# A change to a kernel

A Trainium2 kernel in raw Bass. Each change is traced through the code before it is run; then its result is given, and at the end why.

## The inputs

From the reference program:

~~~python
kernel_name = 'mk_sandwich_d1_jaxref_r4_2e3101'
~~~

The reference program's inputs, by name, type and shape:

~~~text
L0_attn_x: float32 [2, 1024, 1024]
L0_attn_Wq: float32 [1024, 1024]
L0_attn_Wk: float32 [256, 1024]
L0_attn_Wv: float32 [256, 1024]
L0_attn_Wo: float32 [1024, 1024]
L0_ffn_gate_Wq: int32 [2752, 512]
L0_ffn_up_Wq: int32 [2752, 512]
L0_ffn_down_Wq: int32 [1024, 1376]
L0_ffn_gate_scale: float32 [2752, 16]
L0_ffn_gate_zero: float32 [2752, 16]
L0_ffn_up_scale: float32 [2752, 16]
L0_ffn_up_zero: float32 [2752, 16]
L0_ffn_down_scale: float32 [1024, 43]
L0_ffn_down_zero: float32 [1024, 43]
~~~

## The kernel

This version passes the check below. Parts that the changes do not touch are left out, as marked.

~~~python
import numpy as np
import concourse.bass as bass
from concourse import mybir
from contextlib import ExitStack
F32 = mybir.dt.float32
F16 = mybir.dt.float16
BF16 = mybir.dt.bfloat16
I32 = mybir.dt.int32
ACT = mybir.ActivationFunctionType
ALU = mybir.AluOpType
AX = mybir.AxisListType
P = 128
BATCH, T, E = 2, 1024, 1024
TOK = BATCH * T
NT = TOK // P
NC = E // P
HEADS, KVH, DH = 32, 8, 32
GQ = HEADS // KVH
UT = T // P
QW = GQ * P
HALF = DH // 2
GW = 2 * P
NPAIR = HEADS // 8 + 1
TB = 512
NTB = TOK // TB
INTER = 2752
GROUPS, GROUP_I = INTER // 256, 256
LASTW = (INTER - GROUPS * GROUP_I) // 2
EPS = 1e-5
XS = 1024.0
FS = 512.0
QS = 2.0 ** -24
MS = 2.0 ** 15
HS = 2.0 ** -45
SV, SK, SQ, SO, SG, SU, SD = 0, 1, 2, 6, 7, 8, 9
NSCALE = 10
REGION = 7 * UT * NC * P
MASKED = -3.0e38
def wait(eng, sem, value):
    if isinstance(value, int) and value <= 0:
        return
    eng.wait_ge(sem, value)
def apart(eng, sem):
    eng.sem_inc(sem, 1)
def loop(eng, first, last, body):
    body(first)
    if last - first > 1:
        with eng.Fori(first + 1, last) as r:
# ... lines 49 to 69 stand in the diff
        ones = sb("ones", [P, P], F32)
        top = sb("top", [P, 16], F32)
        spread4 = sb("spread4", [P, 4], F32)
        ebits = sb("ebits", [P, 16], I32)
        tmp1 = sb("tmp1", [P, 8], F32)
        tmp2 = sb("tmp2", [P, 3], F32)
# ... lines 76 to 80 left out
        XP = ps("xp", [P, NC, P], F32)
        VP = [ps(f"vp{i}", [P, TB], F32) for i in range(2)]
# ... lines 83 to 86 left out
        const_ok = sem("const_ok")
        stats, var_ok, std_ok, rstd_ok, xn_ok = (sem(n) for n in ("stats", "var_ok", "std_ok", "rstd_ok", "xn_ok"))
        tr_ok, hi_ok, lo_ok = sem("tr_ok"), sem("hi_ok"), sem("lo_ok")
        w_max, w_row, w_top, w_all = (sem(n) for n in ("w_max", "w_row", "w_top", "w_all"))
        chain, sc_ok = sem("chain"), sem("sc_ok")
        w_hi, w_scaled, lo_dve, lo_pool = sem("w_hi"), sem("w_scaled"), sem("lo_dve"), sem("lo_pool")
# ... lines 93 to 103 stand in the diff
        def gathered(g):
            return PR[1][1] if g < N_EARLY else VP[0]
# ... lines 106 to 111 left out
        def _(sp):
# ... lines 113 to 148 left out
            for k, t, j in pairs():
                if k < 2:
                    load_w(k + 4)
                elif k < 6:
                    load_w(k + 4)
# ... lines 154 to 166 stand in the diff
            nc.gpsimd.memset(K.ident[:], 0.0).then_inc(const_ok, 1)
            nc.gpsimd.memset(K.identb[:], 0.0).then_inc(const_ok, 1)
            nc.gpsimd.memset(K.maskb[:], 0.0).then_inc(const_ok, 1)
            pool.wait_ge(const_ok, 4)
            for m in (ident32, K.ident, K.identb):
                nc.gpsimd.affine_select(out=m[:], in_=m[:], compare_op=ALU.not_equal, fill=1.0, base=0,
                                        pattern=[[-1, P]], channel_multiplier=1).then_inc(const_ok, 1)
# ... lines 174 to 179 stand in the diff
                                        whl[g][:, 0, :, :], ALU.subtract).then_inc(lo_pool, 1)
            low(1)
# ... lines 182 to 189 stand in the diff
                nc.gpsimd.tensor_tensor(rhl[:, k % 2, :, 1, :], ra[:, k % 2, :, :], rhl[:, k % 2, :, 0, :],
                                        ALU.subtract).then_inc(r_lo, 1)
        @block.vector
        def _(dve):
            links = [0]
            def link(ins):
                links[0] += 1
                ins.then_inc(chain, 1)
                dve.wait_ge(chain, links[0])
# ... lines 199 to 231 left out
            def scales(a, b, g):
                dve.wait_ge(w_all, g + 1)
                link(nc.vector.tensor_scalar(ebits[:, a:b], gathered(g)[:, P:P + b - a].bitcast(I32), 0x7F800000, None,
                                             ALU.bitwise_and))
                link(nc.vector.tensor_scalar(ebits[:, a:b], ebits[:, a:b], float(27 << 23), None, ALU.max))
                nc.vector.tensor_scalar(K.sc[:, a:b].bitcast(I32), ebits[:, a:b], -1.0, float(268 << 23),
                                        ALU.mult, ALU.add).then_inc(sc_ok, 1)
                link(nc.vector.tensor_scalar(K.inv[:, a:b].bitcast(I32), ebits[:, a:b], float(14 << 23), None,
                                             ALU.subtract))
# ... lines 241 to 245 left out
            def rotate(k, t):
                if k == 0:
                    dve.wait_ge(tab_in, 16)
# ... lines 249 to 257 stand in the diff
                nc.vector.scalar_tensor_tensor(zab[:], zs[:, 1, :], -1.0, zs[:, 1, :], ALU.mult, ALU.max)\
                    .then_inc(z_step, 1)
# ... lines 260 to 262 left out
                dve.wait_ge(z_step, 2 * m + 2)
                nc.vector.tensor_reduce(own[:, SG + m:SG + m + 1], zab[:], AX.X, ALU.max, apply_absolute_value=True)\
# ... lines 265 to 270 stand in the diff
            greatest(0)
            normalise(1)
# ... lines 273 to 289 left out
            for k, t, j in pairs():
# ... lines 291 to 295 left out
                if n is not None:
                    normalise(n)
# ... lines 298 to 303 stand in the diff
                if k in FFN_AT:
                    ffn_bound(FFN_AT.index(k))
                if k == FFN_AT[2]:
                    dve.wait_ge(w_max, N_GROUPS + N_WO)
# ... lines 308 to 327 stand in the diff
                k = n % 2
                act.wait_ge(var_ok, n + 1)
                wait(act, rstd_ok, n - 1)
                nc.scalar.activation(sd[:, k:k + 1], ve[:, k:k + 1], ACT.Sqrt, scale=XS ** -2).then_inc(std_ok, 1)
# ... lines 332 to 334 left out
            def weight_high(g):
                act.wait_ge(sc_ok, g + 1)
                raw = wraw[:, g % 2, :].rearrange("p (c n) -> p c n", c=NC)
                nc.scalar.activation(whl[g][:, 0, :, :], raw, ACT.Copy, scale=K.sc[:, g:g + 1]).then_inc(w_hi, 1)
                if g >= 1:
                    act.wait_ge(w_hi, g + 1)
                    nc.scalar.activation(raw, raw, ACT.Copy, scale=K.sc[:, g:g + 1]).then_inc(w_scaled, 1)
            def values(n):
# ... lines 343 to 349 stand in the diff
            deviation(1)
            high(0)
# ... lines 352 to 363 left out
            for k, t, j in pairs():
                n = next_tile(k)
                if n is not None:
# ... lines 367 to 372 stand in the diff
                if j == 4 and t + 1 < NTB:
                    for n in range(4 * t + 4, 4 * t + 8):
                        values(n)
        @block.tensor
        def _(pe):
            pe.wait_ge(const_ok, 9)
            def gather(g):
# ... lines 380 to 386 left out
                src = own[:, g:g + 1] if g < N_GROUPS else own[:, SO:SD + 1]
# ... lines 388 to 396 left out
            def transposes(n):
                pe.wait_ge(xn_ok, n + 1)
                wait(pe, lo_ok, n)
                for c in range(NC):
                    last = nc.tensor.transpose(XP[:, c, :], xin[:, n % 3, c * P:(c + 1) * P], ident32[:])
                last.then_inc(tr_ok, 1)
            def values(n):
# ... lines 404 to 407 left out
                for c in range(NC):
                    for a, b in ((0, 0), (0, 1), (1, 0)):
                        last = nc.tensor.matmul(VP[n % 2][:, 0:GW], K.xT[:, a, c, n * P:(n + 1) * P], whl[0][:, b, c, :],
                                                start=(c == 0 and a == b), stop=(c == NC - 1 and a == 1))
                last.then_inc(v_mm, 1)
            def project(k, t, j):
                if t == 0:
                    wait_group(pe, j + 1)
                if k == 1:
# ... lines 417 to 424 stand in the diff
                                                    start=(c == 0 and a == b), stop=(c == NC - 1 and a == 1))
                last.then_inc(p_mm, 1)
# ... lines 427 to 440 left out
            for k, t, j in pairs():
# ... lines 442 to 451 left out
                if k + 3 < N_GROUPS:
                    broadcast(k + 3)
# ... lines 454 to 494 stand in the diff
        cu = K.work[:, RING * QW:RING * QW + 2 * T].rearrange("p (b n) -> p b n", b=2)
# ... lines 496 to 516 stand in the diff
            u, q = divmod(g, NQ)
            return u - 4 if q == 3 and 4 <= u < 4 + NC else None
        def bank_ended(g):
            return [(u, tile_of(s) // 2) for _, u, s in blocks_of(g)
                    if s + 1 == base(tile_of(s) + 1) and tile_of(s) % 2 == 1]
        @block.sync
# ... lines 523 to 541 stand in the diff
                for h in range(GQ):
                    sp.dma_start(den32[h * 32:(h + 1) * 32, :], den[h * DH:h * DH + 1, :]).then_inc(d_flat, 16)
            def spread(u):
                sp.wait_ge(d_inv, u + 1)
                sp.dma_start(K.den_dram[u].rearrange("(p n) -> p n", p=P), rden32[:]).then_inc(d_dram, 16)
                sp.wait_ge(d_dram, (u + 1) * 16)
                wait(sp, norm_ok, u)
# ... lines 549 to 560 stand in the diff
                        load(u + 2)
                    spread(u - 1)
                if u + 1 < UNITS:
                    rows(u + 1)
# ... lines 565 to 593 stand in the diff
                first, final = s == base(l) and l % 2 == 0, s == base(l + 1) - 1 and l % 2 == 1
# ... lines 595 to 604 stand in the diff
                                                p32[:, G % RING, h * P:(h + 1) * P],
                                                start=(first and x == 0), stop=(final and x == 1),
                                                skip_group_check=True)
# ... lines 608 to 624 stand in the diff
                    rows(maxed, min((g + MAX_LEAD) * QB + HB, UNITS * BB))
                for i in range(HB, QB):
                    if st:
                        scores(*st[i])
# ... lines 629 to 647 stand in the diff
                wait(act, norm_ok, u - 1)
                nc.scalar.activation(cu[:, u % 2, a * 2 * P:(a + 1) * 2 * P],
                                     AV[bank % 2][:, 0, :, :].rearrange("p t n -> p (t n)"), ACT.Copy).then_inc(cu_ok, 1)
                wait(act, d_flat, u * 64)
                nc.scalar.activation(den[:, a * 2 * P:(a + 1) * 2 * P],
                                     AV[bank % 2][:, 1, :, :].rearrange("p t n -> p (t n)"), ACT.Copy).then_inc(den_ok, 1)
# ... lines 654 to 672 stand in the diff
                    act.wait_ge(wo_in, 16)
                    wait(act, wo_lo, c)
                    nc.scalar.activation(K.wohl[:, c, 0, :], K.wo_raw[:, c, :], ACT.Copy, scale=K.sc[:, SO:SO + 1])\
# ... lines 676 to 715 stand in the diff
                    nc.vector.scalar_tensor_tensor(K.wohl[:, c, 1, :], K.wo_raw[:, c, :], K.sc[:, SO:SO + 1],
# ... lines 717 to 726 stand in the diff
                nc.gpsimd.affine_select(out=d, in_=d, compare_op=ALU.is_ge, fill=0.0, base=0,
                                        pattern=[[0, GQ], [1, P]], channel_multiplier=-1).then_inc(mask_done, 1)
            def normalise(u):
                pool.wait_ge(d_in, (u + 1) * 64)
                pool.wait_ge(cu_ok, (u + 1) * 4)
                nc.gpsimd.tensor_tensor(cu[:, u % 2, :], cu[:, u % 2, :], rden[:], ALU.mult).then_inc(norm_ok, 1)
            def low(u):
# ... lines 734 to 747 stand in the diff
FACTOR = (0, 2, 1, 3, 6, 5, 4)
BANK = (0, 1, 2, 0, 1, 3, 2)
OPENS = (0, 1, 2, 5)
ITEMS = (1, 3, 0, 2)
# ... lines 752 to 755 left out
N_E = 2 * CHUNKS
D_RING = 4
def phase_tail(nc, K, x, x1_dram, gu_q, gu_sz, down_q, down_sz, h_dram, out):
    with ExitStack() as ctx:
        sb = lambda n, s, d: ctx.enter_context(nc.sbuf_tensor("d_" + n, s, d))
        ps = lambda n, s, d: ctx.enter_context(nc.psum_tensor("d_" + n, s, d))
        sem = lambda n: ctx.enter_context(nc.semaphore("d_" + n))
        xin = sb("xin", [P, 2, E], F32)
        x1 = sb("x1", [P, 2, E], F32)
        zn = sb("zn", [P, 2, E], F32)
        sums = K.sums
# ... lines 767 to 774 left out
        const_ok = sem("const_ok")
# ... lines 776 to 795 left out
        wos, held = K.wos[:].rearrange("p c n -> p (c n)"), K.held[:].bitcast(F16)
# ... lines 797 to 805 left out
        scales = lambda ap: ap.bitcast(F32).rearrange("p (j n) -> p j n", j=4)
# ... lines 807 to 817 left out
        PLACES = (((0, 7, chunks(wc0[:])), (7, 9, chunks(kb(x1_flat, 4, 8))), (9, 16, chunks(kb(held, 0, 14))),
# ... lines 819 to 837 left out
        PS = ps("ps", [P, 8, TB], F32)
        bank = lambda e, j: PS[:, e % 2 * 4 + BANK[j], :]
        Y = [PS[:, 2 * i:2 * i + 2, :].rearrange("p h n -> p (h n)") for i in range(2)]
        ZT = [PS[:, 4 + 2 * i:6 + 2 * i, :].rearrange("p h n -> p (h n)").rearrange("p (c q) -> p c q", c=NC) for i in range(2)]
        D = [PS[:, 2 * i:2 * i + 2, :].rearrange("p h n -> p (h n)") for i in range(4)]
# ... lines 843 to 860 left out
        def _(sp):
            def load(i):
                wait(sp, x1_ok, i - 1)
                sp.dma_start(xin[:, i % 2, :], xv[tile_at(i)]).then_inc(x_in[i % 2], 16)
# ... lines 865 to 958 left out
            for i in range(NT):
# ... lines 960 to 964 left out
                sp.wait_ge(*((o_ok, i + 1) if i < NT - 1 else (o_last, 1)))
# ... lines 966 to 968 left out
            for k in range(2):
# ... lines 970 to 977 stand in the diff
                    j0 = c % 4 * 2 * P + c // 4
                    last = nc.tensor.transpose(ZT[i % 2][:, c, :], zn[:, i % 2, j0:j0 + 2 * P - 1:2], ident32[:])
                last.then_inc(zt_mm, 1)
# ... lines 981 to 1552 left out
def build(nc, x, wqkv, wo, szs, gu_q, gu_sz, down_q, down_sz, tables, q_dram, k_dram, den_dram, x1_dram, h_dram, out):
    K = Shared()
    K.q_dram, K.k_dram, K.den_dram = q_dram, k_dram, den_dram
    with ExitStack() as ctx:
        sb = lambda n, s, d: ctx.enter_context(nc.sbuf_tensor(n, s, d))
        K.ident = sb("ident", [P, P], F16)
        K.identb = sb("identb", [P, P], BF16)
        K.sc = sb("sc", [P, 16], F32)
        K.inv = sb("inv", [P, 16], F32)
        K.k_score = sb("k_score", [P, 4], F32)
        K.sc_gu = sb("sc_gu", [P, 2], F32)
        K.k_att, K.k_y, K.k_gate, K.k_h = (sb(n, [P, 1], F32) for n in ("k_att", "k_y", "k_gate", "k_h"))
        region = sb("region", [P, REGION], F16)
        K.xT = region[:, 0:2 * NC * TOK].rearrange("p (x c n) -> p x c n", x=2, c=NC)
        K.weights = region[:, 2 * NC * TOK:].rearrange("p (g x c n) -> p g x c n", g=N_GROUPS, x=2, c=NC)
        K.work = region[:, 0:REGION - 2 * NC * TOK].bitcast(F32)
# ... lines 1569 to 1585 stand in the diff
    wavelen = (f(2.0 * np.pi) / inv).astype(f)
    scaled = np.where(wavelen > f(2048), inv / f(32.0), inv).astype(f)
    smooth = ((f(2048) / wavelen - f(1.0)) / f(3.0)).astype(f)
    smoothed = ((f(1.0) - smooth) * scaled / f(32.0) + smooth * scaled).astype(f)
    scaled = np.where(~(wavelen < 2048) & ~(wavelen > 512), smoothed, scaled).astype(f)
# ... lines 1591 to 1597 stand in the diff
                for x in range(2)]
    q = [np.concatenate(halves(range(8 * j, 8 * j + 8))) for j in range(HEADS // 8)]
# ... lines 1600 to 1603 left out
def kernel(**inputs):
# ... lines 1605 to 1610 left out
    wo = a["attn_Wo"].T.reshape(NC, P, E).transpose(1, 0, 2).reshape(P, NC * E)
    order = chunked()
    gu_q = np.concatenate([a["ffn_" + m + "_Wq"][i].T for i in order for m in ("gate", "up")], 1)
    gu_sz = np.concatenate([a["ffn_" + m][i].T for i in order
                            for m in ("gate_scale", "gate_zero", "up_scale", "up_zero")], 1)
    down_sz = np.stack([a["ffn_down_scale"].T, a["ffn_down_zero"].T], 1)
# ... lines 1617 to 1627 left out
    inner = lambda n, s, t: nc.dram_tensor(n, s, t, kind="Internal").ap()
    q_dram, k_dram = inner("q_rows", (2, E, TOK), F16), inner("k_rows", (2, KVH * DH, TOK), F16)
    den_dram = inner("den_rows", (UNITS, GQ * T), F32)
    x1 = inner("x1_rows", (TOK, E), F32)
    h_dram = inner("h_rows", (2 * (GROUPS + 1), P, 2, TOK), F16)
# ... lines 1633 to 1638 left out
~~~

## The check

Each version is built for the chip and then run in the instruction-level simulator with its race detector on. The run must end, and the outputs must be finite and agree with the reference within bounds. A version can fail by a data race, a semaphore race, a deadlock, NaN or inf, wrong values, a read of memory that it has not written, or a refusal by the build. The simulator fills memory that was never written with NaN and refuses most reads of bytes that still belong to an earlier tile. The race detector takes semaphore waits and drains, with what follows from them, as order. Queue order serves between TensorE's matmuls and transposes, except in the row-tile case below; on another engine it does not order a compute instruction's write after an earlier compute instruction's read, whatever the distance. It also counts as data races, when nothing orders them, two engines on one PSUM bank and 32-partition quadrant, reads included; two matmuls from different row tiles of one tiling mode into one bank and quadrant; and two Pool instructions in which different Q7 cores both read or both write the same 16 partitions, the cores being counted from each operand's start partition. A wait on an engine's compute instruction covers its earlier compute instructions. Most reads of SBUF or PSUM bytes last written under another tensor's name are refused, padding included.

## Change 1, to the kernel above

~~~diff
--- before.py
+++ after.py
@@ -49,21 +49,97 @@
             body(r)
     body(last)
 N_GROUPS, N_WO, N_EARLY = 6, 4, 3
-FFN_AT, LOAD_Z_AT = (13, 15, 16), (12, 13, 15)
+FFN_AT, LOAD_Z_AT = (4, 9, 14), (3, 8, 13)
+UNITS, BB, QB = 2 * KVH, 36, 6
+HB = QB // 2
+NQ = BB // QB
+NQUADS = UNITS * NQ
+MAX_LEAD = NQ + 2
+EARLY_BLOCKS, BESIDE_BLOCKS = MAX_LEAD * QB, BB
+STORED = 7
+RING, ST_RING, M_RING = 2 * QB, 3, 3
+def base(l):
+    return l * (l + 1) // 2
+def tile_of(s):
+    l = 0
+    while base(l + 1) <= s:
+        l += 1
+    return l
+def key_tile(s):
+    l = tile_of(s)
+    return l if s == base(l) else s - base(l) - 1
+def blocks_of(g):
+    if not 0 <= g < NQUADS:
+        return []
+    return [(g * QB + i, g // NQ, g % NQ * QB + i) for i in range(QB)]
+def unit_maxed(g):
+    u, q = divmod(g + MAX_LEAD, NQ)
+    return u if q == NQ - 1 and 0 <= u < UNITS else None
+def place_of(u):
+    return u // KVH, u % KVH
+def load_unit(sp, K, u):
+    b, r = place_of(u)
+    for row, hl in ((0, 0), (DH, 1), (2 * DH, 0)):
+        src = K.q_dram[hl, r * P:(r + 1) * P, b * T:(b + 1) * T].rearrange("(h d) n -> d h n", h=GQ)
+        sp.dma_start(K.qst[u % 3][row:row + DH, :, :], src).then_inc(K.ld_in[u % 3], 16)
+    for row, hl in ((0, 0), (DH, 0), (2 * DH, 1)):
+        sp.dma_start(K.kst[u % 3][row:row + DH, :], K.k_dram[hl, r * DH:(r + 1) * DH, b * T:(b + 1) * T])\
+            .then_inc(K.ld_in[u % 3], 16)
+def store_rows(sp, K, u):
+    for hl in range(2):
+        sp.dma_start(K.qst[u % 3][96 + hl:97 + hl, :, :], K.mrow[hl * 32:(hl + 1) * 32, :]).then_inc(K.rows_in, 16)
+def multiply_for_max(nc, pe, K, bank, G):
+    u, s = divmod(G, BB)
+    l, kt = tile_of(s), key_tile(s)
+    if s == 0:
+        pe.wait_ge(K.ld_in[u % 3], (u // 3 + 1) * 96)
+    wait(pe, K.m_red, G - M_RING + 1)
+    diagonal = s == base(l)
+    if diagonal:
+        nc.tensor.matmul(bank, K.identb[:], K.maskb[:], start=True, stop=False, skip_group_check=True)
+    for h in range(GQ):
+        last = nc.tensor.matmul(bank[:, h * P:(h + 1) * P], K.qst[u % 3][0:96, h, l * P:(l + 1) * P],
+                                K.kst[u % 3][0:96, kt * P:(kt + 1) * P],
+                                start=not diagonal, stop=True, skip_group_check=True)
+    last.then_inc(K.m_mm, 1)
+def greatest_of_block(nc, dve, K, bank, G):
+    u, s = divmod(G, BB)
+    l = tile_of(s)
+    dve.wait_ge(K.m_mm, G + 1)
+    if s == 0:
+        wait(dve, K.m_all, u)
+    nc.vector.tensor_reduce(K.mpart[:, :, l, s - base(l)], bank.rearrange("p (h c) -> p h c", h=GQ), AX.X, ALU.max)\
+        .then_inc(K.m_red, 1)
+def greatest_of_unit(nc, dve, K, u):
+    dve.wait_ge(K.m_red, (u + 1) * BB)
+    nc.vector.tensor_reduce(K.negm[:], K.mpart[:].rearrange("p h t k -> p (h t) k"), AX.X, ALU.max, negate=True)\
+        .then_inc(K.m_all, 1)
+    dve.wait_ge(K.m_all, u + 1)
+    wait(dve, K.rows_t, u)
+    nc.vector.tensor_scalar(K.maug[:, 0, :], K.negm[:], 1.0 / MS, None, ALU.mult).then_inc(K.maug_hi, 1)
+    dve.wait_ge(K.maug_hi, u + 1)
+    nc.vector.scalar_tensor_tensor(K.maug[:, 1, :], K.negm[:], 1.0 / MS, K.maug[:, 0, :], ALU.mult, ALU.subtract)\
+        .then_inc(K.maug_ok, 1)
+def turn_rows(nc, K, bank):
+    nc.tensor.transpose(bank.bitcast(F16)[0:2 * GQ * UT, 0:P], K.maug[:].rearrange("p x n -> p (x n)"), K.ident[:])\
+        .then_inc(K.rows_t, 1)
+def copy_rows(nc, K, bank):
+    nc.scalar.activation(K.mrow[:], bank.bitcast(F16)[0:2 * GQ * UT, 0:P], ACT.Copy).then_inc(K.rows_out, 1)
 def phase_project(nc, K, x, wqkv, wo, szs, tables):
     with ExitStack() as ctx:
         sb = lambda n, s, d: ctx.enter_context(nc.sbuf_tensor("a_" + n, s, d))
         ps = lambda n, s, d: ctx.enter_context(nc.psum_tensor("a_" + n, s, d))
         sem = lambda n: ctx.enter_context(nc.semaphore("a_" + n))
         whl = [K.weights[:, g, :, :, :] for g in range(N_GROUPS)]
-        wraw = sb("wraw", [P, 2, NC * GW], F32)
-        xin = sb("xin", [P, 3, E], F32)
-        tab = sb("tab", [P, 3, T], F32)
-        ra = sb("ra", [P, 2, 2, TB], F32)
-        rb = sb("rb", [P, 2, 2, TB], F32)
-        rhl = sb("rhl", [P, 2, 2, 2, TB], F16)
+        wraw = K.early[:, 0:2 * NC * GW].rearrange("p (i n) -> p i n", i=2)
+        xin = K.early[:, 2 * NC * GW:].rearrange("p (i n) -> p i n", i=3)
+        spare = K.wos[:].rearrange("p c n -> p (c n)").bitcast(F32)
+        tab = spare[:, 0:2 * T].rearrange("p (x n) -> p x n", x=2)
+        ra, rb = (spare[:, 2 * T + i * 4 * TB:2 * T + (i + 1) * 4 * TB].rearrange("p (k x n) -> p k x n", k=2, x=2)
+                  for i in range(2))
+        rhl = spare[:, 2 * T + 8 * TB:2 * T + 12 * TB].bitcast(F16).rearrange("p (k h x n) -> p k h x n", k=2, h=2, x=2)
         ident32 = sb("ident32", [P, P], F32)
-        zs = sb("zs", [P, 2, 344], F32)
+        zs = spare[:, 2 * T + 12 * TB:2 * T + 12 * TB + 688].rearrange("p (i n) -> p i n", i=2)
         zab = sb("zab", [P, 344], F32)
         wpart = sb("wpart", [P, N_WO], F32)
         own = sb("own", [P, 16], F32)
@@ -93,11 +169,17 @@
         z_step, z_used, rest_max = sem("z_step"), sem("z_used"), sem("rest_max")
         v_mm, v_out = sem("v_mm"), sem("v_out")
         p_mm, r_mul, r_add, r_hi, r_lo = (sem(n) for n in ("p_mm", "r_mul", "r_add", "r_hi", "r_lo"))
-        r_out = [sem("r_out0"), sem("r_out1")]
+        r_out = K.r_out
+        MB = [XP[:, 4 * i:4 * i + 4, :].rearrange("p c q -> p (c q)") for i in range(2)] + [VP[1][:]]
         xv = x.rearrange("(n p) e -> n p e", p=P)
         block = ctx.enter_context(nc.Block())
         def pairs():
             return [(k, k // NPAIR, k % NPAIR) for k in range(NTB * NPAIR)]
+        LAST_PAIR = NTB * NPAIR - 1
+        def beside(k):
+            n = BESIDE_BLOCKS // NPAIR + 1
+            first = (k - (LAST_PAIR + 1 - NPAIR)) * n
+            return range(first, min(first + n, BESIDE_BLOCKS)) if first >= 0 else range(0)
         def next_tile(k):
             t, j = divmod(k, NPAIR)
             return 4 * (t + 1) + j if t + 1 < NTB and j < 4 else None
@@ -154,13 +236,21 @@
                 n = next_tile(k)
                 if n is not None and n + 2 < NT:
                     load_x(n + 2)
+                if k == 10:
+                    for i in range(2):
+                        sp.wait_ge(r_out[i], 64 * ((STORED + 1 - i) // 2))
+                    sp.wait_ge(w_max, N_GROUPS + N_WO)
+                    sp.wait_ge(lo_pool, N_GROUPS - 1)
+                    load_unit(sp, K, 0)
+                    load_unit(sp, K, 1)
+                if k == LAST_PAIR:
+                    sp.wait_ge(K.rows_out, 1)
+                    store_rows(sp, K, 0)
                 store(k, t, j)
                 if k in LOAD_Z_AT:
                     m = LOAD_Z_AT.index(k)
                     load_z(2 * m)
                     load_z(2 * m + 1)
-            for i in range(2):
-                sp.wait_ge(r_out[i], 64 * NTB * NPAIR // 2)
         @block.gpsimd
         def _(pool):
             nc.gpsimd.memset(ident32[:], 0.0).then_inc(const_ok, 1)
@@ -174,6 +264,10 @@
             nc.gpsimd.affine_select(out=K.maskb[:], in_=K.maskb[:], compare_op=ALU.is_ge, fill=MASKED, base=0,
                                     pattern=[[0, GQ], [-1, P]], channel_multiplier=1).then_inc(const_ok, 1)
             nc.gpsimd.memset(ones[:], 1.0).then_inc(const_ok, 1)
+            pool.wait_ge(const_ok, 9)
+            nc.gpsimd.memset(K.kst01[96:98, :, :], MS).then_inc(const_ok, 1)
+            pool.wait_ge(const_ok, 10)
+            nc.gpsimd.memset(K.mpart[:], MASKED).then_inc(const_ok, 1)
             def low(g):
                 pool.wait_ge(w_scaled, g)
                 nc.gpsimd.tensor_tensor(whl[g][:, 1, :, :], wraw[:, g % 2, :].rearrange("p (c n) -> p c n", c=NC),
@@ -182,8 +276,9 @@
             low(2)
             for k, t, j in pairs():
                 pool.wait_ge(r_mul, 2 * k + 2)
-                nc.gpsimd.tensor_tensor(ra[:, k % 2, :, :], ra[:, k % 2, :, :], rb[:, k % 2, :, :], ALU.add)\
-                    .then_inc(r_add, 1)
+                for half, op in ((0, ALU.subtract), (1, ALU.add)):
+                    nc.gpsimd.tensor_tensor(ra[:, k % 2, half, :], ra[:, k % 2, half, :], rb[:, k % 2, 1 - half, :], op)\
+                        .then_inc(r_add, 1)
                 if k + 3 < N_GROUPS:
                     low(k + 3)
                 pool.wait_ge(r_hi, k + 1)
@@ -249,9 +344,9 @@
                 dve.wait_ge(p_mm, k + 1)
                 wait(dve, r_lo, k - 1)
                 t0 = t % 2 * TB
-                for out, half, first in ((ra, 0, 1), (rb, 1, 0)):
+                for out, half in ((ra, 0), (rb, 1)):
                     src = PR[k % 2][half][:, None, :].broadcast_to([P, 2, TB])
-                    nc.vector.tensor_tensor(out[:, k % 2, :, :], src, tab[:, first:first + 2, t0:t0 + TB], ALU.mult)\
+                    nc.vector.tensor_tensor(out[:, k % 2, :, :], src, tab[:, :, t0:t0 + TB], ALU.mult)\
                         .then_inc(r_mul, 1)
             def ffn_bound(m):
                 dve.wait_ge(z_in, 32 * (m + 1))
@@ -265,6 +360,21 @@
                     .then_inc(rest_max, 1)
                 dve.wait_ge(rest_max, m + 1)
                 dve.sem_inc(z_used, 1)
+            def constants():
+                scales(SO, SD + 1, N_GROUPS)
+                root = float(np.sqrt(np.float32(DH)))
+                nc.vector.tensor_scalar(tmp1[:, 0:4], K.inv[:, SQ:SQ + 4], 2.0 ** 14 / root, None, ALU.mult)
+                nc.vector.tensor_scalar(tmp2[:, 0:1], K.inv[:, SK:SK + 1], 2.0 ** 14, None, ALU.mult)
+                nc.vector.tensor_scalar(tmp1[:, 4:5], K.inv[:, SV:SV + 1], 2.0 ** 14, None, ALU.mult)
+                nc.vector.tensor_scalar(tmp1[:, 5:6], K.inv[:, SG:SG + 1], 2.0 ** 17, None, ALU.mult)
+                nc.vector.tensor_scalar(tmp2[:, 1:2], K.inv[:, SU:SU + 1], 2.0 ** 18, None, ALU.mult)
+                nc.vector.tensor_scalar(K.k_gate[:], K.inv[:, SG:SG + 1], 2.0 / FS, None, ALU.mult)
+                nc.vector.tensor_scalar(K.sc_gu[:], K.sc[:, SG:SU + 1], 0.5, None, ALU.mult)
+                link(nc.vector.tensor_scalar(K.k_h[:], K.sc[:, SG:SG + 1], HS * 2.0 * XS / FS, None, ALU.mult))
+                nc.vector.tensor_scalar(K.k_score[:], tmp1[:, 0:4], tmp2[:, 0:1], None, ALU.mult)
+                nc.vector.tensor_tensor(K.k_att[:], tmp1[:, 4:5], K.inv[:, SO:SO + 1], ALU.mult)
+                link(nc.vector.tensor_tensor(K.k_y[:], tmp1[:, 5:6], tmp2[:, 1:2], ALU.mult))
+                link(nc.vector.tensor_tensor(K.k_y[:], K.k_y[:], K.inv[:, SD:SD + 1], ALU.mult))
             statistics(0)
             normalise(0)
             statistics(1)
@@ -298,6 +408,14 @@
                 if k + 3 < N_GROUPS:
                     highest(k + 3)
                     scales(k + 3, k + 4, k + 3)
+                if k == LAST_PAIR:
+                    constants()
+                if k == LAST_PAIR + 1 - NPAIR:
+                    dve.wait_ge(const_ok, 11)
+                for G in beside(k):
+                    greatest_of_block(nc, dve, K, MB[G % M_RING], G)
+                if k == LAST_PAIR:
+                    greatest_of_unit(nc, dve, K, 0)
                 rotate(k, t)
                 if n is not None:
                     low(n)
@@ -308,20 +426,8 @@
                     nc.vector.tensor_reduce(own[:, SO:SO + 1], wpart[:], AX.X, ALU.max).then_inc(rest_max, 1)
                 if k == 17:
                     highest(N_GROUPS)
-            scales(SO, SD + 1, N_GROUPS)
-            root = float(np.sqrt(np.float32(DH)))
-            nc.vector.tensor_scalar(tmp1[:, 0:4], K.inv[:, SQ:SQ + 4], 2.0 ** 14 / root, None, ALU.mult)
-            nc.vector.tensor_scalar(tmp2[:, 0:1], K.inv[:, SK:SK + 1], 2.0 ** 14, None, ALU.mult)
-            nc.vector.tensor_scalar(tmp1[:, 4:5], K.inv[:, SV:SV + 1], 2.0 ** 14, None, ALU.mult)
-            nc.vector.tensor_scalar(tmp1[:, 5:6], K.inv[:, SG:SG + 1], 2.0 ** 17, None, ALU.mult)
-            nc.vector.tensor_scalar(tmp2[:, 1:2], K.inv[:, SU:SU + 1], 2.0 ** 18, None, ALU.mult)
-            nc.vector.tensor_scalar(K.k_gate[:], K.inv[:, SG:SG + 1], 2.0 / FS, None, ALU.mult)
-            nc.vector.tensor_scalar(K.sc_gu[:], K.sc[:, SG:SU + 1], 0.5, None, ALU.mult)
-            link(nc.vector.tensor_scalar(K.k_h[:], K.sc[:, SG:SG + 1], HS * 2.0 * XS / FS, None, ALU.mult))
-            nc.vector.tensor_scalar(K.k_score[:], tmp1[:, 0:4], tmp2[:, 0:1], None, ALU.mult)
-            nc.vector.tensor_tensor(K.k_att[:], tmp1[:, 4:5], K.inv[:, SO:SO + 1], ALU.mult)
-            link(nc.vector.tensor_tensor(K.k_y[:], tmp1[:, 5:6], tmp2[:, 1:2], ALU.mult))
-            link(nc.vector.tensor_tensor(K.k_y[:], K.k_y[:], K.inv[:, SD:SD + 1], ALU.mult))
+            for G in range(BESIDE_BLOCKS, EARLY_BLOCKS):
+                greatest_of_block(nc, dve, K, MB[G % M_RING], G)
         @block.scalar
         def _(act):
             def deviation(n):
@@ -343,7 +449,7 @@
                 act.wait_ge(v_mm, n + 1)
                 nc.scalar.activation(K.vals[:, n, :], VP[n % 2][:, 0:GW], ACT.Copy, scale=QS).then_inc(v_out, 1)
             def rotated_high(k):
-                act.wait_ge(r_add, k + 1)
+                act.wait_ge(r_add, 2 * k + 2)
                 wait(act, r_out[k % 2], 64 * (k // 2))
                 nc.scalar.activation(rhl[:, k % 2, :, 0, :], ra[:, k % 2, :, :], ACT.Copy).then_inc(r_hi, 1)
             deviation(0)
@@ -367,6 +473,9 @@
                     deviation(n)
                 if k + 3 < N_GROUPS:
                     weight_high(k + 3)
+                if k == LAST_PAIR:
+                    act.wait_ge(K.rows_t, 1)
+                    copy_rows(nc, K, VP[0][:])
                 rotated_high(k)
                 if n is not None:
                     high(n)
@@ -417,8 +526,13 @@
                     pe.wait_ge(sc_ok, N_EARLY)
                 pe.wait_ge(lo_ok, 4 * t + 4)
                 wait(pe, r_mul, 2 * k - 2)
+                blocks = list(beside(k))
+                if k == LAST_PAIR + 1 - NPAIR:
+                    pe.wait_ge(v_out, NT)
                 for half in range(2):
                     for c in range(NC):
+                        if (half * NC + c) % 2 == 1 and blocks:
+                            multiply_for_max(nc, pe, K, MB[blocks[0] % M_RING], blocks.pop(0))
                         for a, b in ((0, 0), (0, 1), (1, 0)):
                             last = nc.tensor.matmul(PR[k % 2][half][:], whl[j + 1][:, a, c, half * P:(half + 1) * P],
                                                     K.xT[:, b, c, t * TB:(t + 1) * TB],
@@ -454,41 +568,17 @@
                 if j == 4 and t + 1 < NTB:
                     for n in range(4 * t + 4, 4 * t + 8):
                         values(n)
-UNITS, BB, QB = 2 * KVH, 36, 6
-HB = QB // 2
-NQ = BB // QB
-NQUADS = UNITS * NQ
-MAX_LEAD = NQ + 2
-RING, ST_RING, M_RING = 2 * QB, 3, 3
-def base(l):
-    return l * (l + 1) // 2
-def tile_of(s):
-    l = 0
-    while base(l + 1) <= s:
-        l += 1
-    return l
-def key_tile(s):
-    l = tile_of(s)
-    return l if s == base(l) else s - base(l) - 1
-def blocks_of(g):
-    if not 0 <= g < NQUADS:
-        return []
-    return [(g * QB + i, g // NQ, g % NQ * QB + i) for i in range(QB)]
-def unit_maxed(g):
-    u, q = divmod(g + MAX_LEAD, NQ)
-    return u if q == NQ - 1 and 0 <= u < UNITS else None
+            pe.wait_ge(K.maug_ok, 1)
+            pe.wait_ge(sc_ok, N_GROUPS + 1)
+            turn_rows(nc, K, VP[0][:])
+            for G in range(BESIDE_BLOCKS, EARLY_BLOCKS):
+                multiply_for_max(nc, pe, K, MB[G % M_RING], G)
 def phase_attention(nc, K, wo):
     with ExitStack() as ctx:
         sb = lambda n, s, d: ctx.enter_context(nc.sbuf_tensor("b_" + n, s, d))
         ps = lambda n, s, d: ctx.enter_context(nc.psum_tensor("b_" + n, s, d))
         sem = lambda n: ctx.enter_context(nc.semaphore("b_" + n))
-        qst = sb("qst", [P, 3, GQ, T], F16)
-        kst = sb("kst", [P, 3, T], F16)
         ones = sb("ones", [P, DH], F32)
-        mpart = sb("mpart", [P, GQ, UT, UT], F32)
-        negm = sb("negm", [P, GQ * UT], F32)
-        maug = sb("maug", [P, 2, GQ * UT], F16)
-        mrow = sb("mrow", [2 * GQ * UT, P], F16)
         den32 = sb("den32", [P, 32], F32)
         rden32 = sb("rden32", [P, 32], F32)
         p32 = K.work[:, 0:RING * QW].rearrange("p (r n) -> p r n", r=RING)
@@ -496,21 +586,22 @@
         den = K.work[:, RING * QW + 2 * T:RING * QW + 3 * T]
         rden = K.work[:, RING * QW + 3 * T:RING * QW + 4 * T]
         ST = [ps(f"st{i}", [P, QW], F32) for i in range(ST_RING)]
-        M = [ps(f"m{i}", [P, QW], F32) for i in range(M_RING)]
+        M = [ps(f"m{i}", [P, QW], F32)[:] for i in range(M_RING)]
         AV = [ps(f"av{i}", [P, 2, 2, P], F32) for i in range(2)]
         const_ok, wo_in = sem("const_ok"), sem("wo_in")
-        ld_in = [sem(f"ld_in{i}") for i in range(3)]
-        m_mm, m_red, m_all, maug_hi, maug_ok = (sem(n) for n in ("m_mm", "m_red", "m_all", "maug_hi", "maug_ok"))
-        rows_t, rows_out, rows_in = sem("rows_t"), sem("rows_out"), sem("rows_in")
+        m_all, maug_ok, rows_t, rows_out, rows_in, mpart = K.m_all, K.maug_ok, K.rows_t, K.rows_out, K.rows_in, K.mpart
         st_done, exp_done, mask_done, av_done = (sem(n) for n in ("st_done", "exp_done", "mask_done", "av_done"))
         cu_ok, den_ok = sem("cu_ok"), sem("den_ok")
         d_flat, d_inv, d_dram, d_in = sem("d_flat"), sem("d_inv"), sem("d_dram"), sem("d_in")
         norm_ok, c_hi, c_lo = sem("norm_ok"), sem("c_hi"), sem("c_lo")
         wo_hi, wo_lo = sem("wo_hi"), sem("wo_lo")
+        l_inv, l_cu, l_hi, l_lo = sem("l_inv"), sem("l_cu"), sem("l_hi"), sem("l_lo")
+        FINAL = UNITS - 1
         block = ctx.enter_context(nc.Block())
-        FIRST, LAST = -MAX_LEAD, NQUADS + 1
+        LAST = NQUADS + 1
         def context_of(u, half):
-            return K.ctxT[:, :, u % 2, half, u // 2, :]
+            b, r = place_of(u)
+            return K.ctxT[:, :, b, half, r, :]
         def by_tile(ap):
             return ap.rearrange("p (n q) -> p n q", q=P)
         def wo_chunk(g):
@@ -523,19 +614,11 @@
         def _(sp):
             def load(u):
                 wait(sp, st_done, (u - 2) * BB)
-                r, b = u // 2, u % 2
-                for row, hl in ((0, 0), (DH, 1), (2 * DH, 0)):
-                    src = K.q_dram[hl, r * P:(r + 1) * P, b * T:(b + 1) * T].rearrange("(h d) n -> d h n", h=GQ)
-                    sp.dma_start(qst[row:row + DH, u % 3, :, :], src).then_inc(ld_in[u % 3], 16)
-                for row, hl in ((0, 0), (DH, 0), (2 * DH, 1)):
-                    sp.dma_start(kst[row:row + DH, u % 3, :], K.k_dram[hl, r * DH:(r + 1) * DH, b * T:(b + 1) * T])\
-                        .then_inc(ld_in[u % 3], 16)
+                load_unit(sp, K, u)
             def rows(u):
                 sp.wait_ge(rows_out, u + 1)
                 wait(sp, st_done, (u - 2) * BB)
-                for hl in range(2):
-                    sp.dma_start(qst[96 + hl:97 + hl, u % 3, :, :],
-                                 mrow[hl * 32:(hl + 1) * 32, :]).then_inc(rows_in, 16)
+                store_rows(sp, K, u)
             def flatten(u):
                 sp.wait_ge(den_ok, (u + 1) * 4)
                 wait(sp, d_inv, u)
@@ -549,12 +632,11 @@
                 for h in range(GQ):
                     src = K.den_dram[u:u + 1, h * T:(h + 1) * T]
                     sp.dma_start(rden[h * DH:(h + 1) * DH, :], src.partition_broadcast(DH)).then_inc(d_in, 16)
-            load(0)
-            load(1)
+            for i in range(2):
+                sp.wait_ge(K.r_out[i], 64 * NTB * NPAIR // 2)
             load(2)
-            rows(0)
             sp.dma_start(K.wo_raw, wo.rearrange("p (c n) -> p c n", c=NC)).then_inc(wo_in, 16)
-            for u in range(UNITS + 1):
+            for u in range(UNITS):
                 if u > 0:
                     flatten(u - 1)
                     if u + 2 < UNITS:
@@ -565,29 +647,15 @@
             sp.wait_ge(wo_in, 16)
         @block.tensor
         def _(pe):
-            pe.wait_ge(const_ok, 3)
+            pe.wait_ge(const_ok, 2)
             def scores(G, u, s):
                 l = tile_of(s)
                 if s == 0:
                     pe.wait_ge(rows_in, (u + 1) * 32)
                 wait(pe, exp_done, G - ST_RING + 1)
                 kt = key_tile(s)
-                nc.tensor.matmul(ST[G % ST_RING][:], kst[0:98, u % 3, kt * P:(kt + 1) * P],
-                                 qst[0:98, u % 3, :, l * P:(l + 1) * P], start=True, stop=True).then_inc(st_done, 1)
-            def scores_for_max(G, u, s):
-                l, kt = tile_of(s), key_tile(s)
-                if s == 0:
-                    pe.wait_ge(ld_in[u % 3], (u // 3 + 1) * 96)
-                wait(pe, m_red, G - M_RING + 1)
-                diagonal = s == base(l)
-                if diagonal:
-                    nc.tensor.matmul(M[G % M_RING][:], K.identb[:], K.maskb[:], start=True, stop=False,
-                                     skip_group_check=True)
-                for h in range(GQ):
-                    last = nc.tensor.matmul(M[G % M_RING][:, h * P:(h + 1) * P], qst[0:96, u % 3, h, l * P:(l + 1) * P],
-                                            kst[0:96, u % 3, kt * P:(kt + 1) * P],
-                                            start=not diagonal, stop=True, skip_group_check=True)
-                last.then_inc(m_mm, 1)
+                nc.tensor.matmul(ST[G % ST_RING][:], K.kst[u % 3][0:98, kt * P:(kt + 1) * P],
+                                 K.qst[u % 3][0:98, :, l * P:(l + 1) * P], start=True, stop=True).then_inc(st_done, 1)
             def weigh(G, u, s):
                 l = tile_of(s)
                 bank = u * 4 + l // 2
@@ -595,10 +663,13 @@
                 pe.wait_ge(exp_done, G + 1)
                 if s == base(l):
                     pe.wait_ge(mask_done, u * UT + l + 1)
-                if first:
+                if first and bank - 2 < FINAL * 4:
                     wait(pe, den_ok, bank - 1)
-                kt = u % 2 * UT + key_tile(s)
-                v = K.vals[:, kt, u // 2 * DH:(u // 2 + 1) * DH]
+                elif first:
+                    pe.wait_ge(l_cu, bank - 1 - FINAL * 4)
+                b, r = place_of(u)
+                kt = b * UT + key_tile(s)
+                v = K.vals[:, kt, r * DH:(r + 1) * DH]
                 for x, lhs in ((0, v), (1, ones[:])):
                     for h in range(GQ):
                         last = nc.tensor.matmul(AV[bank % 2][h * DH:(h + 1) * DH, x, l % 2, :], lhs,
@@ -608,17 +679,16 @@
                 last.then_inc(av_done, 1)
             def rows(u, G):
                 pe.wait_ge(maug_ok, u + 1)
-                wait(pe, m_red, min(G, UNITS * BB))
-                nc.tensor.transpose(M[G % M_RING].bitcast(F16)[0:2 * GQ * UT, 0:P],
-                                    maug[:].rearrange("p x n -> p (x n)"), K.ident[:]).then_inc(rows_t, 1)
-            for g in range(FIRST, LAST):
+                wait(pe, K.m_red, min(G, UNITS * BB))
+                turn_rows(nc, K, M[G % M_RING])
+            for g in range(LAST):
                 st, m, av = blocks_of(g), blocks_of(g + MAX_LEAD), blocks_of(g - 1)
                 maxed = unit_maxed(g - 1)
                 for i in range(HB):
                     if st:
                         scores(*st[i])
                     if m:
-                        scores_for_max(*m[i])
+                        multiply_for_max(nc, pe, K, M[m[i][0] % M_RING], m[i][0])
                 for b in av:
                     weigh(*b)
                 if maxed is not None:
@@ -629,19 +699,18 @@
                     if m:
                         if i == HB and maxed is not None:
                             pe.wait_ge(rows_out, maxed + 1)
-                        scores_for_max(*m[i])
+                        multiply_for_max(nc, pe, K, M[m[i][0] % M_RING], m[i][0])
         @block.scalar
         def _(act):
             def exps(G, u, s):
                 act.wait_ge(st_done, G + 1)
                 wait(act, av_done, G - RING + 1)
                 nc.scalar.activation(p32[:, G % RING, :], ST[G % ST_RING][:], ACT.Exp,
-                                     scale=K.k_score[:, u // 4:u // 4 + 1]).then_inc(exp_done, 1)
+                                     scale=K.k_score[:, place_of(u)[1] // 2:place_of(u)[1] // 2 + 1]).then_inc(exp_done, 1)
             def rows(u, G):
                 act.wait_ge(rows_t, u + 1)
                 wait(act, rows_in, u * 32)
-                nc.scalar.activation(mrow[:], M[G % M_RING].bitcast(F16)[0:2 * GQ * UT, 0:P], ACT.Copy)\
-                    .then_inc(rows_out, 1)
+                copy_rows(nc, K, M[G % M_RING])
             def empty(u, a):
                 bank = u * 4 + a
                 act.wait_ge(av_done, u * BB + base(2 * a + 2))
@@ -654,19 +723,27 @@
             def high(u):
                 act.wait_ge(norm_ok, u + 1)
                 nc.scalar.activation(context_of(u, 0), by_tile(cu[:, u % 2, :]), ACT.Copy).then_inc(c_hi, 1)
-            for g in range(FIRST, LAST + 5):
+            def last_high(a):
+                act.wait_ge(l_cu, a + 1)
+                nc.scalar.activation(context_of(FINAL, 0)[:, 2 * a:2 * a + 2, :],
+                                     by_tile(cu[:, FINAL % 2, :])[:, 2 * a:2 * a + 2, :], ACT.Copy).then_inc(l_hi, 1)
+            for g in range(LAST + 1):
                 st = blocks_of(g)
                 maxed = unit_maxed(g - 1)
                 for b in st[0:HB]:
                     exps(*b)
                 for u, a in bank_ended(g - 1):
-                    empty(u, a)
+                    if u < FINAL:
+                        empty(u, a)
                 if maxed is not None:
                     rows(maxed, min((g + MAX_LEAD) * QB + HB, UNITS * BB))
                 for b in st[HB:QB]:
                     exps(*b)
+                for u, a in bank_ended(g - 1):
+                    if u == FINAL:
+                        last_high(a)
                 u, q = divmod(g - 4, NQ)
-                if q == 0 and 0 < u <= UNITS:
+                if q == 0 and 0 < u < UNITS:
                     high(u - 1)
                 c = wo_chunk(g)
                 if c is not None:
@@ -676,40 +753,39 @@
                         .then_inc(wo_hi, 1)
         @block.vector
         def _(dve):
-            dve.wait_ge(const_ok, 3)
-            def block_max(G, u, s):
-                l = tile_of(s)
-                dve.wait_ge(m_mm, G + 1)
-                if s == 0:
-                    wait(dve, m_all, u)
-                nc.vector.tensor_reduce(mpart[:, :, l, s - base(l)], M[G % M_RING][:].rearrange("p (h c) -> p h c", h=GQ),
-                                        AX.X, ALU.max).then_inc(m_red, 1)
-            def unit_max(u):
-                dve.wait_ge(m_red, (u + 1) * BB)
-                nc.vector.tensor_reduce(negm[:], mpart[:].rearrange("p h t k -> p (h t) k"), AX.X, ALU.max,
-                                        negate=True).then_inc(m_all, 1)
-                dve.wait_ge(m_all, u + 1)
-                wait(dve, rows_t, u)
-                nc.vector.tensor_scalar(maug[:, 0, :], negm[:], 1.0 / MS, None, ALU.mult).then_inc(maug_hi, 1)
-                dve.wait_ge(maug_hi, u + 1)
-                nc.vector.scalar_tensor_tensor(maug[:, 1, :], negm[:], 1.0 / MS, maug[:, 0, :], ALU.mult, ALU.subtract)\
-                    .then_inc(maug_ok, 1)
             def invert(u):
                 dve.wait_ge(d_flat, (u + 1) * 64)
                 wait(dve, d_dram, u * 16)
                 nc.vector.reciprocal(rden32[:], den32[:]).then_inc(d_inv, 1)
-            for g in range(FIRST, LAST + 4):
+            def last_context(a):
+                bank = FINAL * 4 + a
+                dve.wait_ge(av_done, FINAL * BB + base(2 * a + 2))
+                dve.wait_ge(m_all, UNITS)
+                wait(dve, l_cu, a)
+                inverse = mpart[:].rearrange("p h t k -> p (h t k)")
+                nc.vector.reciprocal(inverse, AV[bank % 2][:, 1, :, :].rearrange("p t n -> p (t n)")).then_inc(l_inv, 1)
+                dve.wait_ge(l_inv, a + 1)
+                here = cu[:, FINAL % 2, a * 2 * P:(a + 1) * 2 * P]
+                nc.vector.tensor_tensor(here, AV[bank % 2][:, 0, :, :].rearrange("p t n -> p (t n)"), inverse, ALU.mult)\
+                    .then_inc(l_cu, 1)
+                dve.wait_ge(l_hi, a + 1)
+                nc.vector.tensor_tensor(context_of(FINAL, 1)[:, 2 * a:2 * a + 2, :], by_tile(here),
+                                        context_of(FINAL, 0)[:, 2 * a:2 * a + 2, :], ALU.subtract).then_inc(l_lo, 1)
+            for g in range(LAST + 1):
                 m = blocks_of(g + MAX_LEAD)
                 for b in m[0:HB]:
-                    block_max(*b)
+                    greatest_of_block(nc, dve, K, M[b[0] % M_RING], b[0])
                 u, q = divmod(g - 2, NQ)
-                if q == 0 and 0 < u <= UNITS:
+                if q == 0 and 0 < u < UNITS:
                     invert(u - 1)
+                for u, a in bank_ended(g - 1):
+                    if u == FINAL:
+                        last_context(a)
                 for b in m[HB:QB]:
-                    block_max(*b)
+                    greatest_of_block(nc, dve, K, M[b[0] % M_RING], b[0])
                 u = unit_maxed(g)
                 if u is not None:
-                    unit_max(u)
+                    greatest_of_unit(nc, dve, K, u)
                 c = wo_chunk(g - 1)
                 if c is not None:
                     dve.wait_ge(wo_hi, c + 1)
@@ -717,10 +793,9 @@
                                                    K.wohl[:, c, 0, :], ALU.mult, ALU.subtract).then_inc(wo_lo, 1)
         @block.gpsimd
         def _(pool):
-            nc.gpsimd.memset(kst[96:98, :, :], MS).then_inc(const_ok, 1)
+            nc.gpsimd.memset(ones[:], 1.0).then_inc(const_ok, 1)
             pool.wait_ge(const_ok, 1)
-            nc.gpsimd.memset(ones[:], 1.0).then_inc(const_ok, 1)
-            nc.gpsimd.memset(mpart[:], MASKED).then_inc(const_ok, 1)
+            nc.gpsimd.memset(K.kst[2][96:98, :], MS).then_inc(const_ok, 1)
             def mask(G, u, s):
                 pool.wait_ge(exp_done, G + 1)
                 d = p32[:, G % RING, :].rearrange("p (h q) -> p h q", h=GQ)
@@ -734,14 +809,14 @@
                 pool.wait_ge(c_hi, u + 1)
                 nc.gpsimd.tensor_tensor(context_of(u, 1), by_tile(cu[:, u % 2, :]), context_of(u, 0), ALU.subtract)\
                     .then_inc(c_lo, 1)
-            for g in range(0, LAST + 5):
+            for g in range(LAST + 1):
                 for G, u, s in blocks_of(g):
                     if s == base(tile_of(s)):
                         mask(G, u, s)
                 u, q = divmod(g - 3, NQ)
-                if q == 0 and 0 < u <= UNITS:
+                if q == 0 and 0 < u < UNITS:
                     normalise(u - 1)
-                if q == 2 and 0 < u <= UNITS:
+                if q == 2 and 0 < u < UNITS:
                     low(u - 1)
 N_SUM = 9
 N_PROD, CHUNKS = 7, 2 * (GROUPS + 1)
@@ -970,8 +1045,9 @@
                 sp.wait_ge(o_out[k], 16 * NT // 2)
         @block.tensor
         def _(pe):
-            pe.wait_ge(const_ok, 2)
             def transposes(i):
+                if i == 0:
+                    pe.wait_ge(const_ok, 2)
                 pe.wait_ge(zn_ok, i + 1)
                 wait(pe, zt_out, i - 1)
                 for c in range(NC):
@@ -1569,17 +1645,34 @@
         K.ctxT = region[:, REGION - 2 * NC * TOK:].rearrange("p (n b x c q) -> p n b x c q", n=UT, b=BATCH, x=2, c=NC)
         K.X = region[:].rearrange("p (n m x c q) -> p n m x c q", n=UT, m=7, x=2, c=NC // 2)
         K.region = region
-        with nc.sbuf_tensor("held", [P, N_SUM * TB], F32) as held:
-            K.vals = held[:, 0:NT * GW].rearrange("p (n c) -> p n c", n=NT)
-            K.maskb = held[:, NT * GW:NT * GW + QW // 2].bitcast(BF16)
-            K.sums = held[:].rearrange("p (s n) -> p s n", s=N_SUM)
+        held = sb("held", [P, N_SUM * TB], F32)
+        wos = sb("wos", [P, NC + 1, 2 * E], F16)
+        K.held, K.wos = held, wos
+        K.vals = held[:, 0:NT * GW].rearrange("p (n c) -> p n c", n=NT)
+        K.maskb = held[:, NT * GW:NT * GW + QW // 2].bitcast(BF16)
+        K.sums = held[:].rearrange("p (s n) -> p s n", s=N_SUM)
+        K.wohl = wos[:, 0:NC, :].rearrange("p c (x n) -> p c x n", x=2)
+        K.wo_raw = wos[:, 1:NC + 1, :].bitcast(F32)
+        with ExitStack() as heads:
+            sb = lambda n, s, d: heads.enter_context(nc.sbuf_tensor(n, s, d))
+            sem = lambda n: heads.enter_context(nc.semaphore(n))
+            K.early = sb("early", [P, 2 * NC * GW + 3 * E], F32)
+            kst01 = sb("kst01", [P, 2, T], F16)
+            K.mpart = sb("mpart", [P, GQ, UT, UT], F32)
+            K.negm = sb("negm", [P, GQ * UT], F32)
+            K.maug = sb("maug", [P, 2, GQ * UT], F16)
+            K.mrow = sb("mrow", [2 * GQ * UT, P], F16)
+            K.kst01 = kst01
+            units = K.early[:].bitcast(F16)
+            K.qst = [units[:, i * GQ * T:(i + 1) * GQ * T].rearrange("p (h n) -> p h n", h=GQ) for i in range(3)]
+            K.kst = [kst01[:, 0, :], kst01[:, 1, :], units[:, 3 * GQ * T:3 * GQ * T + T]]
+            K.ld_in = [sem(f"ld_in{i}") for i in range(3)]
+            K.m_mm, K.m_red, K.m_all, K.maug_hi, K.maug_ok = (sem(n) for n in ("m_mm", "m_red", "m_all", "maug_hi", "maug_ok"))
+            K.rows_t, K.rows_out, K.rows_in = sem("rows_t"), sem("rows_out"), sem("rows_in")
+            K.r_out = [sem("r_out0"), sem("r_out1")]
             phase_project(nc, K, x, wqkv, wo, szs, tables)
-            with nc.sbuf_tensor("wos", [P, NC + 1, 2 * E], F16) as wos:
-                K.wohl = wos[:, 0:NC, :].rearrange("p c (x n) -> p c x n", x=2)
-                K.wo_raw = wos[:, 1:NC + 1, :].bitcast(F32)
-                phase_attention(nc, K, wo)
-                K.wos, K.held = wos, held
-                phase_tail(nc, K, x, x1_dram, gu_q, gu_sz, down_q, down_sz, h_dram, out)
+            phase_attention(nc, K, wo)
+        phase_tail(nc, K, x, x1_dram, gu_q, gu_sz, down_q, down_sz, h_dram, out)
 def rope_tables():
     f = np.float32
     inv = (f(1.0) / np.power(f(500000.0), np.arange(0, DH, 2, dtype=f) / f(DH))).astype(f)
@@ -1591,7 +1684,7 @@
     ang = (np.arange(T, dtype=f)[:, None] * scaled[None]).astype(f)
     cos, sin = np.cos(ang).T * f(QS), np.sin(ang).T * f(QS)
     rows = np.arange(P) % HALF
-    return np.ascontiguousarray(np.stack([-sin[rows], cos[rows], sin[rows]], 1)).astype(f)
+    return np.ascontiguousarray(np.stack([cos[rows], sin[rows]], 1)).astype(f)
 def column_groups():
     def halves(heads):
         return [np.concatenate([np.arange(h * DH + x * HALF, h * DH + (x + 1) * HALF) for h in heads])
~~~

### Trace

1. The diff in order.
- Constants and shared helpers: STORED=7, EARLY_BLOCKS=48, BESIDE_BLOCKS=36; `load_unit`, `store_rows`, `multiply_for_max`, `greatest_of_*`, `turn_rows`, `copy_rows`.
- Projection buffers: wraw and xin become views of K.early; tab, ra, rb, rhl and zs become views of wos. MB lies on XP (two banks) and VP[1].
- SP: units 0 and 1 load at k=10, and rows are stored at k=19. The final r_out waits leave the phase.
- Pool: memsets of kst01 and mpart; the rotation add is split in two.
- DVE: constants move to k=19, with maxima beside pairs 15..19 and 12 more afterwards.
- ACT: r_add counts double, and `copy_rows` uses VP[0]. PE: interleaved maxima, then `turn_rows`.
- Attention: new unit order, start at g=0, and the last unit normalised by DVE from PSUM.
- Tail: PE's const_ok wait moves. Build: new allocations. Tables: two planes.

2. Views. early holds 2*8*256+3*1024 = 7168 floats, or 14336 f16. qst[0] and qst[1] fill f16 0..8191, which are floats 0..4095, exactly wraw. qst[2] and kst[2] end at f16 13312, inside xin. In wos (9216 floats), tab takes 0..2047, ra to 4095, rb to 6143, rhl to 8191 and zs to 8879. Nothing overlaps.

3. Does SBUF still fit? Outer: 512 for the identities, 168 for constants, 114688 for region, 18432 for held and 36864 for wos, together 170664. The head tensors add 28672+4096+1024+128+128+256 = 34304, giving 204968. The printed phase A tensors add about 2668, giving 207636 against about 212,800. The old total of the same parts was about 204756. The unprinted small tensors and padding have about 5,200 bytes; their lines are left out, so this remains a modest risk.

4. Rotation. ra = x0*(cos,sin) and rb = x1*(cos,sin). Half 0 is ra0-rb1 = x0cos-x1sin; half 1 is ra1+rb0 = x0sin+x1cos. The old `-sin` plane gave the same. Pool adds twice per pair and ACT waits 2k+2. DVE reuses a slot only after r_lo of k-2.

5. Is q_dram complete when SP loads at k=10? Units 0 and 1 have b=0 and r=0,1. They need K pairs k=0,5 and Q pairs k=1,6. SP waits r_out[0]>=256 (k=0,2,4,6) and r_out[1]>=192 (k=1,3,5). Could increments of store 8 stand in for store 6? `rotated_high(8)` waits r_out[0]>=256 before the data of store 8 exists, and rotated_high(7) waits 192. The earlier increments are complete; this closes.

6. wraw's readers before that load: `w_max` 10 covers the maxima, and `lo_pool` 5 covers groups 1..5, each after w_scaled. Where the four Wo maxima are issued is left out. The DVE wait at k=14 only asks that they come by then.

7. Beside blocks. n=8, so k=15 takes 0..7, k=16 takes 8..15 and k=19 takes 32..35. `project` has eight odd places, so every block is issued. Do MB banks have old readers? XP: `lo_ok` 16 at t=3. VP[1]: `pe.wait_ge(v_out, NT)`, met by ACT's values at k=14. For block G, PE waits m_red G-2, and DVE takes the blocks of k before rotate(k). rotate(15) waits p_mm 16, which comes after all eight. PE's project(16) needs r_mul 30, from rotate(14). No cycle appears.

8. `constants` at k=19 waits w_all 7 before blocks 32..35. If PE broadcast group 6 only after project(19), block 35 would wait for m_red 33 and hang. The broadcast call is in left-out lines; DVE's highest(6) at k=17 leaves k=18 as a natural place. The printed lines give no cycle.

9. VP[0]: PE turns rows after maug_ok 1 and sc_ok 7. The DVE read of gathered(6) is linked before the sc_ok instruction, so the bank is free. ACT copies after rows_t 1 and SP stores after rows_out 1. DVE produced maug before rotate(19), so none of these waits on a later item.

10. Written bytes. const_ok reaches 9 before kst01's memset (10) and mpart's (11); DVE waits 11 at k=15. kst01 rows 96..97 are read in attention only. kst[2] rows 96..97 are set by the second attention memset, and PE waits 2. Load rows 0..95 are disjoint from these.

11. Phase crossing. Stores 18 and 19 may still read rhl in wos. Attention SP waits 640 on both r_out semaphores before load(2) and before Wo enters wos. The semaphores live outside both phases. mrow is rewritten only after rows_in 32. Attention's first maxima are G=48 at g=0, matching EARLY_BLOCKS; unit 1's rows come at g=4.

12. New unit order: b=u//8, r=u%8. Scores use r//2, vals use kt=b*8+key tile, context uses (b,r). The old scale index u//4 with u=2r+b was also r//2.

13. Last unit, 15. Banks 60..63 end at s=2, 9, 20, 35, in g=90, 91, 93, 95. Bank 62 waits l_cu 1 and is first weighed at PE g=92; DVE computes it at g=91 after av_done. Bank 63 waits l_cu 2 at PE g=94; DVE computes it at g=92. ACT's last_high(0) is at g=91 after exps that need no l_cu. Unit 14 finishes: invert at 92, normalise at 93, high at 94, low at 95, each within range(98).

14. Could DVE overwrite cu[1] while Pool's low(13) reads it? low(13) is issued at g=89, and the masks of unit 15 follow on Pool at g=90. av_done of unit 15 follows mask_done, and a wait covers earlier Pool instructions. This closes. mpart as `inverse` has 256 floats, is free at m_all 16, and is reused after l_cu a. Each DVE operation has at most one PSUM input, within the Trainium skill's PSUM rule.

15. PSUM for the final bank: DVE's reads finish at l_cu before PE refills, and the other AV bank is a different bank. The tail's const_ok wait still precedes the first transpose; other PE uses of those constants are not printed.

16. Weighing: no printed line gives a fault. The riskiest new access is loading units over wraw, closed by the r_out, w_max and lo_pool waits at k=10. Remaining doubt lies in the unprinted broadcast position and small tensors. The forecast is a pass.

Verdict before the run: it passes the check (chance of passing: 73 in 100).

### Result

The version passed the check. It also gave the right result on a Trainium2 chip.

## Why change 1 passed

A near version failed with a data race:

~~~text
RaceCondition: Serialization hazard (Pool instruction with Q7 core 6 writing SBUF partitions 96-111 then Pool instruction with Q7 core 0 writing SBUF partitions 96-111): the earlier instruction is Pool instruction #14 and engine Pool is only synchronized with Pool instructions through #8 when the current instruction issues; two Q7 cores both reading, or both writing, the same 16 SBUF partitions at the same time can corrupt data and hang the Pool engine (seen on trn2 hardware). Make the Pool engine wait for the earlier instruction's completion before it issues the current one.
Earlier instruction:
[cut]
~~~

From that version to this one:

~~~diff
--- before.py
+++ after.py
@@ -265,6 +265,7 @@
                                     pattern=[[0, GQ], [-1, P]], channel_multiplier=1).then_inc(const_ok, 1)
             nc.gpsimd.memset(ones[:], 1.0).then_inc(const_ok, 1)
-            for i in range(2):
-                nc.gpsimd.memset(K.kst[i][96:98, :], MS)
+            pool.wait_ge(const_ok, 9)
+            nc.gpsimd.memset(K.kst01[96:98, :, :], MS).then_inc(const_ok, 1)
+            pool.wait_ge(const_ok, 10)
             nc.gpsimd.memset(K.mpart[:], MASKED).then_inc(const_ok, 1)
             def low(g):
@@ -411,5 +412,5 @@
                     constants()
                 if k == LAST_PAIR + 1 - NPAIR:
-                    dve.wait_ge(const_ok, 10)
+                    dve.wait_ge(const_ok, 11)
                 for G in beside(k):
                     greatest_of_block(nc, dve, K, MB[G % M_RING], G)
@@ -794,4 +795,5 @@
         def _(pool):
             nc.gpsimd.memset(ones[:], 1.0).then_inc(const_ok, 1)
+            pool.wait_ge(const_ok, 1)
             nc.gpsimd.memset(K.kst[2][96:98, :], MS).then_inc(const_ok, 1)
             def mask(G, u, s):
@@ -1661,4 +1663,5 @@
             K.maug = sb("maug", [P, 2, GQ * UT], F16)
             K.mrow = sb("mrow", [2 * GQ * UT, P], F16)
+            K.kst01 = kst01
             units = K.early[:].bitcast(F16)
             K.qst = [units[:, i * GQ * T:(i + 1) * GQ * T].rearrange("p (h n) -> p h n", h=GQ) for i in range(3)]
~~~

The place most easily broken is Pool's own queue, where a memset starting at partition 96 stands between memsets starting at partition 0. In a Pool compute instruction the Q7 cores count from the operand's start partition. Core 6 therefore writes 96-111 for `ones[:]` or `K.mpart[:]`, while core 0 writes them for `K.kst01[96:98, :, :]`. The check, restated in the message, forbids two cores from writing the same 16 partitions unordered. The GPSIMD skill page adds that consecutive Pool instructions are no barrier between cores.

Here `const_ok` counts four memsets, four selects and `ones`, so `pool.wait_ge(const_ok, 9)` completes `ones` before the write at 96. `pool.wait_ge(const_ok, 10)` completes that write before the `K.mpart` memset.

The near version had neither wait, and its `K.kst[i]` memsets raised no semaphore. Its message names core 6 then core 0 on 96-111, with Pool synchronized only through #8 when #14 is the earlier instruction. The pair is likely `ones` and the first `kst` memset. Attention had the same form, `ones` then `K.kst[2][96:98, :]`; `pool.wait_ge(const_ok, 1)` now separates them, and that case alone was not run. DVE's count rises to 11 for the extra increment.

The trace in hindsight. Recounted: 207636 bytes printed and about 5,200 left, `const_ok` 9, 10 and 11, eight odd places per `project`, r_out 256 and 192, bank ends at g=90, 91, 93 and 95.

The forecast rested on steps 5, 7, 11 and 13, which close the early loads, the interleaved maxima, the phase crossing and the last unit. Step 10 stated the order that `const_ok` gives `K.kst01[96:98, :, :]` and its Pool neighbours, but only for written bytes; it never asked which Q7 cores they use, so the danger in the near version went unexamined.

Steps 3, 6, 8 and 15 leaned on left-out lines. The pass settles the space doubt of step 3 and the broadcast doubt of step 8: the build fits and nothing hangs.

To carry over. When a change adds a Pool compute instruction whose operand starts at a partition other than 0, count the Q7 cores from that start and look for a Pool wait or drain that gives completion both before and after it, wherever it and a neighbour both read or both write the same 16 partitions through different cores.
